# A change to a kernel

A Trainium2 kernel in raw Bass. Each change is traced through the code before it is run; then its result is given, and at the end why.

## The inputs

From the reference program:

~~~python
kernel_name = 'mk_seq_preln_d1_jaxref_r4_9b5737'
~~~

The reference program's inputs, by name, type and shape:

~~~text
L0_attn_x: float32 [8, 1024, 256]
L0_attn_mem: float32 [64, 256]
L0_attn_wq: float32 [256, 256]
L0_attn_wk: float32 [256, 256]
L0_attn_wv: float32 [256, 256]
L0_attn_wo: float32 [256, 256]
L0_attn_w1: float32 [1024, 256]
L0_attn_b1: float32 [1024]
L0_attn_w2: float32 [256, 1024]
L0_attn_b2: float32 [256]
L0_attn_lin1: float32 [256, 256]
L0_attn_lin2: float32 [256, 256]
L0_attn_alpha: float32 []
L0_attn_theta: float32 []
L0_ffn_gate_w: float32 [8, 256]
L0_ffn_gate_b: float32 [8]
L0_ffn_W1: float32 [8, 256, 1024]
L0_ffn_b1: float32 [8, 1024]
L0_ffn_W2: float32 [8, 1024, 256]
L0_ffn_b2: float32 [8, 256]
~~~

## The kernel

This version passes the check below. Parts that the changes do not touch are left out, as marked.

~~~python
import numpy as np
import concourse.bass as bass
from concourse import mybir
from concourse.alu_op_type import AluOpType as ALU
from contextlib import ExitStack
F32 = mybir.dt.float32
F32R = mybir.dt.float32r
BF16 = mybir.dt.bfloat16
I32 = mybir.dt.int32
U16 = mybir.dt.uint16
ACTF = mybir.ActivationFunctionType
AX = mybir.AxisListType
P = 128
B, S, D = 8, 1024, 256
HID = 1024
HEADS, DH = 4, 64
NMEM = 64
NT = B * S
NBLK = NT // P
GRP = 4
NGRP = NBLK // GRP
NPAIR = NBLK // 2
KC = D // P
HC = HID // P
E, TOPK = 8, 2
# ... lines 26 to 32 left out
NPR = 3
T = GRP * P
SIZES = [GRP] * (NBLK // GRP)
NCH = len(SIZES)
NZ = 3
# ... lines 38 to 59 left out
    def at(self, *key):
        n = self.count.get(key if len(key) > 1 else key[0], 0)
        return self.sem, self.base + n * self.step if n else 0
# ... lines 63 to 68 left out
        self.engine, self.seen = engine, {}
    def wait_ge(self, sem, value):
        if value > self.seen.get(sem.num, 0):
            self.engine.wait_ge(sem, value)
            self.seen[sem.num] = value
# ... lines 74 to 85 left out
        self.keys = [sb(f"keys_{k}", [P, KC * 9 * P], F32R) for k in ("h", "l")]
# ... lines 87 to 154 left out
def attention_phase(nc, io, sems, shared, next_xT, next_b1, oT_out):
    with ExitStack() as ctx:
        made = []
        def sb(name, shape, dt=F32):
            return ctx.enter_context(nc.sbuf_tensor(name, shape, dt))
        def ps(name, shape, dt=F32):
            return ctx.enter_context(nc.psum_tensor(name, shape, dt))
        def signal(name, events, step=1):
            made.append(Signal(sems, name, events, step))
            return made[-1]
        pr = [sb(f"prob{i}", [P, HEADS, 2 * P]) for i in range(NPR)]
# ... lines 166 to 169 left out
        neg_half = sb("neg_half", [P, GRP])
# ... lines 171 to 175 left out
        w1h, w1l = shared.w1
# ... lines 177 to 200 left out
        use = bank_order()
        turn = {u: n for n, u in enumerate(use)}
        kinds = {k: [u[1:] for u in use if u[0] == k] for k in ("x", "qk", "v", "o")}
# ... lines 204 to 225 left out
        exp_made, pt_high, av_full = (signal(n, turns) for n in ("exp_made", "pt_high", "av_full"))
        out_full, w1_high, w2T_high = signal("out_full", kinds["o"]), signal("w1_high", range(4)), signal("w2T_high", range(2))
        half_set, rstd_made = signal("half_set", [0]), signal("rstd_made", groups)
        xT_low, prob_made = signal("xT_low", kinds["x"]), signal("prob_made", turns)
# ... lines 230 to 246 left out
        def bank(*u):
            return ps_p[turn[u] % 3]
        def freed(*u):
            n = turn[u] - 3
            if n < 0:
                return half_set.sem, 0
            kind, *key = use[n]
            return {"x": xT_high, "qk": qk_low, "v": v_low, "o": out_full}[kind].at(*key)
# ... lines 255 to 349 left out
        def scalar(e):
# ... lines 351 to 387 left out
            def soft(g):
                p, sm = pr[g % NPR], small[g % NPR]
# ... lines 390 to 436 left out
        def vector(e):
# ... lines 438 to 491 left out
            def maxima(g):
                p, sm, mask = pr[g % NPR], small[g % NPR], place(g)[2]
# ... lines 494 to 504 left out
            def invert(g):
                sm = small[g % NPR]
# ... lines 507 to 551 left out
        def gpsimd(e):
# ... lines 553 to 564 left out
            def normalise(g):
                p, sm = pr[g % NPR], small[g % NPR]
# ... lines 567 to 698 left out
def gradient_banks():
    z = [("z", g, i) for g in range(TILES) for i in range(2)]
    out = [("hT", g, i) for g in range(2) for i in range(2)] + [("pred", 0), ("dT", 0)]
    for p in range(1, PAIRS):
# ... lines 703 to 710 left out
        g1 = [("g1", p - 1, t) for t in range(4)]
# ... lines 712 to 723 left out
def final_part(C):
    return C, len(parts_of(C)) - 1
# ... lines 726 to 731 left out
def gradient_phase(nc, io, sems, shared, halves, g1, g2, b1n, b2n, first_xT, b1_in, oT_out, chunk_in):
    with ExitStack() as ctx:
        made = []
        def sb(name, shape, dt=F32):
            return ctx.enter_context(nc.sbuf_tensor(name, shape, dt))
        def ps(name, shape, dt=F32):
            return ctx.enter_context(nc.psum_tensor(name, shape, dt))
        def signal(name, events, step=1):
            made.append(Signal(sems, name, events, step))
            return made[-1]
# ... lines 742 to 744 left out
        w1h, w1l = shared.w1
        w2Th, w2Tl = shared.w2T()
        w2h, w2l = sb("w2_h", [P, KC, HID], F32R), sb("w2_l", [P, KC, HID], F32R)
# ... lines 748 to 774 left out
        kinds = {k: [u[1:] if len(u) > 2 else u[1] for u in z_use + other_use if u[0] == k]
                 for k in ("z", "hT", "pred", "dT", "dh", "g2", "g1")}
        tiles, pairs = range(TILES), range(PAIRS)
        cols = [slice(0, 512), slice(512, 1024)]
# ... lines 779 to 786 left out
        z_done, hT_done, pred_done, dT_done, dh_done, g2_done, g1_done = (
# ... lines 788 to 801 left out
        xT_low, xn_low = signal("g_xT_low", pairs), signal("g_xn_low", pairs)
        w2_low = signal("w2_low", range(2))
# ... lines 804 to 811 left out
        w2_high = signal("w2_high", range(2))
# ... lines 813 to 817 left out
        def bank(*u):
            return banks[turn[u] % ZBANKS if u[0] == "z" else ZBANKS + turn[u] % (8 - ZBANKS)]
        def freed(*u):
            if u[0] == "z":
                n = turn[u] - ZBANKS
                return rest_made.at(*z_use[n][1:]) if n >= 0 else bits_set.at(turn[u])
            n = turn[u] - (8 - ZBANKS)
            if n < 0:
                return zeroed.sem, 0
            kind, *key = other_use[n]
            return {"hT": hT_low, "pred": dp_made, "dT": dp_low, "dh": dz_half,
                    "g2": g2_added, "g1": g1_added}[kind].at(*key)
# ... lines 830 to 838 left out
        def tensor(e):
# ... lines 840 to 847 left out
            def transpose_h(p, b):
                g = 2 * p + b
                for half in range(2):
                    acc = bank("hT", g, half)
# ... lines 852 to 857 left out
            def predict(p):
                N, acc = blocks_of(p) * P, bank("pred", p)
# ... lines 860 to 870 left out
            def transpose_d(p):
                acc = bank("dT", p)
# ... lines 873 to 886 left out
            def accumulate_w2(p, t):
                n, acc = blocks_of(p), bank("g2", p, t)
# ... lines 889 to 953 left out
        def scalar(e):
            act = Engine(e)
            def round_xT(p):
                N = blocks_of(p) * P
# ... lines 958 to 965 left out
            def seed(n):
                if n < len(z_use):
                    _, g, i = z_use[n]
# ... lines 969 to 1010 left out
            def round_dT(p):
                N = blocks_of(p) * P
# ... lines 1013 to 1103 left out
        def vector(e):
            dve = Engine(e)
            def rest_xT(p):
                N = blocks_of(p) * P
# ... lines 1108 to 1139 left out
            def residual(p):
                s, N, acc = p % 2, blocks_of(p) * P, bank("pred", p)
                dve.wait_ge(*pred_done.at(p))
                dve.wait_ge(*b2_in.at(0))
                dve.wait_ge(*oT_in[s].at(p))
                dve.wait_ge(*dT_done.at(p - 1))
                dve.wait_ge(*dT_low.at(p - 1))
                for m in range(KC):
                    i = e.scalar_tensor_tensor(
                        dpf[:, m, 0:N], acc[:, m * 2 * P:m * 2 * P + N], b2c[:, m:m + 1], oT_f[s][:, m, 0:N],
                        ALU.add, ALU.subtract, accum_out=db2[:, m, p:p + 1])
                i.then_inc(*dp_made(p))
                if p == NPAIR:
                    dve.wait_ge(*dp_made.at(p))
                    dve.wait_ge(*scale_in.at(0))
                    for m in range(KC):
                        i = e.tensor_tensor(dpf[:, m, 0:N], dpf[:, m, 0:N], row_scale[:], ALU.mult)
                    i.then_inc(*mem_scaled(0))
                    dve.wait_ge(*mem_scaled.at(0))
                    for m in range(KC):
                        i = e.tensor_reduce(db2[:, m, p:p + 1], dpf[:, m, 0:N], AX.X, ALU.add)
                    i.then_inc(*mem_scaled(1))
            def rest_dT(p):
                N = blocks_of(p) * P
# ... lines 1164 to 1182 left out
                e.tensor_tensor(dst, bank("g2", p, t)[:], dst, ALU.add).then_inc(*g2_added(p, t))
# ... lines 1184 to 1188 left out
                e.tensor_tensor(dst, bank("g1", p, t)[:], dst, ALU.add).then_inc(*g1_added(p, t))
# ... lines 1190 to 1199 left out
                e.scalar_tensor_tensor(dst, bank("g2", NPAIR, t)[:], rates[:, 3:4], dst, ALU.mult, ALU.add).then_inc(*g2_added(NPAIR, t))
# ... lines 1201 to 1204 left out
                e.scalar_tensor_tensor(dst, bank("g1", NPAIR, t)[:], rates[:, 3:4], dst, ALU.mult, ALU.add).then_inc(*g1_added(NPAIR, t))
# ... lines 1206 to 1427 left out
    for C in range(NCH):
# ... lines 1429 to 1431 left out
def merge_phase(nc, io, sems, shared, routed, halves, g1, g2, b1n, b2n, chunk_in, first_w1, first_w2):
    with ExitStack() as ctx:
        made = []
        def sb(name, shape, dt=F32):
            return ctx.enter_context(nc.sbuf_tensor(name, shape, dt))
        def ps(name, shape, dt=F32):
            return ctx.enter_context(nc.psum_tensor(name, shape, dt))
        def signal(name, events, step=1, new=False):
            made.append(Signal(sems, name, events, step, new))
            return made[-1]
        w1h, w1l = shared.w1
        w2h, w2l = routed.w2
# ... lines 1444 to 1447 left out
        earlier, ones = sb("m_before", [P, P], BF16), sb("m_ones", [P, P], BF16)
        experts = sb("expert_ids", [P, E])
        neg_half = sb("m_neg_half", [P, GRP])
# ... lines 1451 to 1458 left out
        hh, hl = sb("m_hh", [P, HC, T], F32R), sb("m_hl", [P, HC, T], F32R)
        om = sb("memT", [P, KC, T])
        omh, oml = (t[:, 2 * KC * D:2 * KC * D + KC * T].rearrange("p (k t) -> p k t", k=KC) for t in shared.keys)
        ga, gb = sb("gate1", [P, KC, T]), sb("gate2", [P, KC, T])
        x1 = [sb("x1_0", [P, GRP, D]), shared.oT[:].rearrange("p (j d) -> p j d", j=GRP)]
# ... lines 1464 to 1472 stand in the diff
        pos_e, pos = sb("router_pos_e", [P, TOPK, GRP, E]), sb("router_pos", [P, TOPK, GRP])
        keep = sb("router_keep", [P, TOPK, GRP])
        slots, slots2 = sb("router_slot", [P, TOPK, GRP]), sb("router_slot2", [P, TOPK, GRP])
        sidx = routed.slot
        tokens = sb("token_numbers", [P, NBLK])
        ps_z = [ps(f"m_ps_z{i}", [P, T]) for i in range(NZ)]
# ... lines 1479 to 1481 left out
        ps_l, ps_c = ps_s[:, 0:GRP * E], ps_s[:, GRP * E:]
        x_v = io["x"].rearrange("(b p) d -> p b d", p=P)
        x1_v = io["out"].rearrange("(b p) d -> p b d", p=P)
        use = merge_banks()
        turn = {u: n for n, u in enumerate(use)}
        kinds = {k: [u[1:] for u in use if u[0] == k] for k in ("gate1", "gate2", "om")}
        chunks = range(NCH)
# ... lines 1489 to 1497 left out
        z_done = signal("m_z_done", hidden_of)
        gate1_done, gate2_done, om_done = (signal(f"m_{k}_done", kinds[k]) for k in ("gate1", "gate2", "om"))
        merged_T, x2T_done, logits_done = (signal(n, tails) for n in ("merged_T", "x2T_done", "logits_done"))
        counts_done = signal("counts_done", chunks)
        h_made, h_low_last = signal("m_h_made", hidden_of), signal("m_h_low_last", chunks)
        xT_low, oT_low = signal("m_xT_low", chunks[1:]), signal("m_oT_low", chunks)
        lin_low, w2_low = signal("lin_low", range(2)), signal("m_w2_low", range(2))
        om_low = signal("m_om_low", kinds["om"])
        term1 = signal("m_term1", chunks)
# ... lines 1507 to 1522 stand in the diff
        rstd_made = signal("m_rstd_made", tails)
        def bank(*u):
            return ps_o[turn[u] % 2]
        def freed(*u):
            n = turn[u] - 2
# ... lines 1528 to 1534 stand in the diff
        def low_made(C, t):
            return h_low_last.at(C) if t == HC - 1 else h_low.at(C, t)
        def tensor(e):
            pe = Engine(e)
            def hidden(C, t):
                mc, N = slice(t * P, (t + 1) * P), SIZES[C] * P
                pe.wait_ge(*xT_low.at(C))
                pe.wait_ge(*h_made.at(*earlier_hidden(C, t, NZ)))
                matmul_split(e, ps_z[(HC * C + t) % NZ][:, 0:N], [(w1h[:, k, mc], w1l[:, k, mc]) for k in range(KC)],
                             [(xTh[:, k, 0:N], xTl[:, k, 0:N]) for k in range(KC)]).then_inc(*z_done(C, t))
            def gate1(C):
                (wh, wl), N = lin[0], SIZES[C] * P
                for m in range(KC):
# ... lines 1548 to 1551 left out
                    matmul_split(e, bank("gate1", C, m)[:, 0:N], [(wh[:, k, mc], wl[:, k, mc]) for k in range(KC)],
                                 [(oTh[:, k, 0:N], oTl[:, k, 0:N]) for k in range(KC)]).then_inc(*gate1_done(C, m))
            def gate2(C):
                (wh, wl), N = lin[1], SIZES[C] * P
                for m in range(KC):
                    mc = slice(m * P, (m + 1) * P)
                    pe.wait_ge(*om_low.at(C, 1))
                    pe.wait_ge(*lin_low.at(1))
                    pe.wait_ge(*freed("gate2", C, m))
                    matmul_split(e, bank("gate2", C, m)[:, 0:N], [(wh[:, k, mc], wl[:, k, mc]) for k in range(KC)],
                                 [(omh[:, k, 0:N], oml[:, k, 0:N]) for k in range(KC)]).then_inc(*gate2_done(C, m))
            def gate2_part(C, n):
                (wh, wl), cols = lin[1], columns(parts_of(C)[n])
                acc = bank("gate2", C, n)[:].rearrange("p (m t) -> p m t", m=KC)
                pe.wait_ge(*om_low.at(C, 1))
                pe.wait_ge(*freed("gate2", C, n))
                for m in range(KC):
                    mc = slice(m * P, (m + 1) * P)
                    i = matmul_split(e, acc[:, m], [(wh[:, k, mc], wl[:, k, mc]) for k in range(KC)],
                                     [(omh[:, k, cols], oml[:, k, cols]) for k in range(KC)])
                i.then_inc(*gate2_done(C, n))
            def memory_out(C, m, half):
                mc, ks, N = slice(m * P, (m + 1) * P), range(4 * half, 4 * half + 4), SIZES[C] * P
                for k in ks:
                    pe.wait_ge(*low_made(C, k))
                pe.wait_ge(*w2_low.at(1))
                if half == 0:
                    pe.wait_ge(*freed("om", C, m))
# ... lines 1580 to 1583 left out
            def residual(C, n):
                blocks = parts_of(C)[n]
                pe.wait_ge(*merged.at(C, n))
                pe.wait_ge(*ident_in.at(0))
                pe.wait_ge(*x2T_full.at(*final_part(C - 1)))
                for j in range(blocks.start, blocks.stop):
                    for m in range(KC):
                        i = e.transpose(ps_r[:, j, m * P:(m + 1) * P], ga[:, m, j * P:(j + 1) * P], ident[:])
                i.then_inc(*merged_T(C, n))
# ... lines 1593 to 1600 left out
            def router(C, n):
# ... lines 1602 to 1604 left out
                pe.wait_ge(*placed.at(C - 1, 1))
                for j in range(blocks.start, blocks.stop):
                    for k in range(KC):
# ... lines 1608 to 1614 stand in the diff
                for j in range(SIZES[C] + 1):
                    out = ps_c[:, j * n_hot:(j + 1) * n_hot].rearrange("p (k x) -> p k x", x=E)
                    top_i = min(j, SIZES[C] - 1)
# ... lines 1618 to 1620 left out
            for C in chunks:
                tail, sent = C >= 1, C >= 2
# ... lines 1623 to 1632 left out
                gate1(C)
# ... lines 1634 to 1638 left out
                if tail:
                    transpose_x2(C - 1, 0)
# ... lines 1641 to 1656 stand in the diff
                r = (HC * C + t) % NZ
                act.wait_ge(*z_done.at(C, t))
                e.activation(sig[r][:, 0:SIZES[C] * P], ps_z[r][:, 0:SIZES[C] * P], ACTF.Sigmoid, bias=b1n[:, t:t + 1]).then_inc(*sig_made(C, t))
            def round_hidden(C, t):
                act.wait_ge(*h_made.at(C, t))
                act.wait_ge(*om_done.at(C - 1, 1))
                e.activation(hh[:, t, 0:SIZES[C] * P], hf[(HC * C + t) % NZ][:, 0:SIZES[C] * P], ACTF.Copy).then_inc(*h_high(C, t))
            def gate1(C, m):
                act.wait_ge(*merged_T.at(*final_part(C - 1)))
                act.wait_ge(*gate1_done.at(C, m))
                e.activation(ga[:, m, 0:SIZES[C] * P], bank("gate1", C, m)[:, 0:SIZES[C] * P], ACTF.Sigmoid).then_inc(*gate1_made(C, m))
            def gate2_part(C, n):
                acc = bank("gate2", C, n)[:].rearrange("p (m t) -> p m t", m=KC)
                act.wait_ge(*merged.at(*final_part(C - 1)))
                act.wait_ge(*gate2_done.at(C, n))
                e.activation(gb[:, :, columns(parts_of(C)[n])], acc, ACTF.Sigmoid).then_inc(*gate2_made(C, n))
            def gate2(C):
                act.wait_ge(*merged.at(*final_part(C - 1)))
                for m in range(KC):
                    act.wait_ge(*gate2_done.at(C, m))
                    e.activation(gb[:, m, 0:SIZES[C] * P], bank("gate2", C, m)[:, 0:SIZES[C] * P], ACTF.Sigmoid).then_inc(*gate2_made(C, m))
# ... lines 1678 to 1688 stand in the diff
                e.activation(xTh[:, :, 0:SIZES[C] * P], xT_f[C % 2][:, :, 0:SIZES[C] * P], ACTF.Copy).then_inc(*xT_high(C))
            def round_oT(C):
                act.wait_ge(*oT_in[C % 2].at(C, final_pair(C)))
                act.wait_ge(*gate1_done.at(C - 1, 1))
                e.activation(oTh[:, :, 0:SIZES[C] * P], oT[C % 2][:, :, 0:SIZES[C] * P], ACTF.Copy).then_inc(*oT_high(C))
            def round_lin(n):
                act.wait_ge(*lin_in[n].at(0))
                e.activation(lin[n][0][:], lin_f[n][:], ACTF.Copy).then_inc(*lin_high(n))
            def round_w2(k):
                r = slice(4 * k, 4 * k + 4)
                e.activation(w2h[:, r], g2[:, r], ACTF.Copy).then_inc(*w2_high(k))
            def copy_x2T(C, n):
                blocks = parts_of(C)[n]
                dst = x2T[:].rearrange("p m (j t) -> p m j t", t=P)[:, :, blocks]
                src = ps_r[:].rearrange("p j (m t) -> p m j t", m=KC)[:, :, blocks]
                act.wait_ge(*x2T_done.at(C, n))
# ... lines 1705 to 1713 stand in the diff
                hidden(C, 1)
                round_hidden(C, 0)
                if tail:
                    gate2(C - 1)
# ... lines 1718 to 1734 left out
                gate1(C, 0)
                round_hidden(C, 7)
                gate1(C, 1)
                if C == 0:
                    round_lin(1)
# ... lines 1740 to 1745 stand in the diff
                    copy_x2T(C - 1, 0)
# ... lines 1747 to 1766 stand in the diff
                r = (HC * C + t) % NZ
                dve.wait_ge(*sig_made.at(C, t))
                dve.wait_ge(*low_made(*earlier_hidden(C, t, NZ)))
                N = SIZES[C] * P
                e.scalar_tensor_tensor(hf[r][:, 0:N], ps_z[r][:, 0:N], b1n[:, t:t + 1], sig[r][:, 0:N], ALU.add, ALU.mult).then_inc(*h_made(C, t))
            def rest_hidden(C, t):
                dve.wait_ge(*h_high.at(C, t))
                N = SIZES[C] * P
                e.tensor_tensor(hl[:, t, 0:N], hf[(HC * C + t) % NZ][:, 0:N], hh[:, t, 0:N], ALU.subtract).then_inc(*h_low_last(C))
            def first_term(C):
                dve.wait_ge(*gate1_made.at(C, 1))
                e.tensor_tensor(ga[:], ga[:], oT[C % 2][:], ALU.mult).then_inc(*term1(C))
# ... lines 1779 to 1784 stand in the diff
                dve.wait_ge(*term1.at(C))
# ... lines 1786 to 1793 stand in the diff
                e.tensor_tensor(xTl[:, :, 0:N], xT_f[C % 2][:, :, 0:N], xTh[:, :, 0:N], ALU.subtract).then_inc(*xT_low(C))
            def rest_oT(C):
                dve.wait_ge(*oT_high.at(C))
                N = SIZES[C] * P
                e.tensor_tensor(oTl[:, :, 0:N], oT[C % 2][:, :, 0:N], oTh[:, :, 0:N], ALU.subtract).then_inc(*oT_low(C))
            def rest_lin(n):
                dve.wait_ge(*lin_high.at(n))
                e.tensor_tensor(lin[n][1][:], lin_f[n][:], lin[n][0][:], ALU.subtract).then_inc(*lin_low(n))
            def rest_w2(k):
                r = slice(4 * k, 4 * k + 4)
                dve.wait_ge(*w2_high.at(k))
                e.tensor_tensor(w2l[:, r], g2[:, r], w2h[:, r], ALU.subtract).then_inc(*w2_low(k))
            def residual(C, n):
                s, blocks = C % 2, parts_of(C)[n]
                dve.wait_ge(*merged_T.at(C, n))
                dve.wait_ge(*x_in[s].at(C))
                dve.wait_ge(*x1_out[s].at(C - 2))
                dve.wait_ge(*x2_made.at(*final_part(C - 2)))
                e.tensor_tensor(x1[s][:, blocks], ps_r[:, blocks], x_t[s][:, blocks], ALU.add).then_inc(*x1_made(C, n))
# ... lines 1813 to 1828 left out
            def norm_apply(C, n):
# ... lines 1830 to 1833 left out
                for j in range(blocks.start, blocks.stop):
                    i = e.tensor_scalar(z[:, j, 0:D], y[:, j], mv[:, j, 0:1], rstd[:, 1, j:j + 1], ALU.subtract, ALU.mult)
                i.then_inc(*x2_made(C, n))
                dve.wait_ge(*tokens_in.at(0))
                dve.wait_ge(*const_set.at(3))
                e.tensor_copy(z[:, blocks, D], tokens[:, C * GRP + blocks.start:C * GRP + blocks.stop]).then_inc(*numbered(C, n))
            def router(C):
                n, wide = SIZES[C], [P, SIZES[C], E]
# ... lines 1842 to 1882 stand in the diff
                dve.wait_ge(*const_set.at(2))
                dve.wait_ge(*placed.at(C - 1, 7))
                for k in range(TOPK):
                    src = ps_c[:, 0:n * n_hot].rearrange("p (j k x) -> p j k x", k=TOPK, x=E)[:, :, k]
                    i = e.tensor_tensor(pos_e[:, k, 0:n], src, counts[:, k].unsqueeze(1).broadcast_to(wide), ALU.add)
                i.then_inc(*placed(C, 0))
                dve.wait_ge(*placed.at(C, 0))
                e.tensor_tensor(counts[:], counts[:], ps_c[:, n * n_hot:(n + 1) * n_hot].rearrange("p (k x) -> p k x", x=E),
                                ALU.add).then_inc(*placed(C, 1))
                e.tensor_tensor(pos_e[:, :, 0:n], pos_e[:, :, 0:n], hot[:, :, 0:n], ALU.mult).then_inc(*placed(C, 2))
                dve.wait_ge(*placed.at(C, 2))
                e.tensor_reduce(pos[:, :, 0:n], pos_e[:, :, 0:n], AX.X, ALU.add).then_inc(*placed(C, 3))
                dve.wait_ge(*placed.at(C, 3))
                e.tensor_scalar(keep[:, :, 0:n], pos[:, :, 0:n], float(CAP), None, ALU.is_lt).then_inc(*placed(C, 4))
                e.scalar_tensor_tensor(slots[:, :, 0:n], idf[:, :, 0:n], float(CAP), pos[:, :, 0:n], ALU.mult, ALU.add).then_inc(*placed(C, 5))
                dve.wait_ge(*placed.at(C, 4))
                e.tensor_scalar(slots2[:, :, 0:n], keep[:, :, 0:n], -OUTSIDE, OUTSIDE, ALU.mult, ALU.add).then_inc(*placed(C, 6))
                dve.wait_ge(*placed.at(C, 6))
                for k in range(TOPK):
# ... lines 1902 to 1913 stand in the diff
                    second_term(C - 1, 0)
                hidden(C, 2)
                if tail:
                    merge(C - 1, 0)
# ... lines 1918 to 1924 stand in the diff
                        rest_oT(0)
                    if (C, t) == (0, 4):
                        rest_lin(0)
                    if (C, t) == (0, 5):
                        rest_w2(0)
                hidden(C, 6)
                if C == 0:
                    rest_w2(1)
# ... lines 1933 to 1942 left out
                if tail:
                    norm_stats(C - 1, 0)
                    norm_apply(C - 1, 0)
                if C + 1 < NCH:
                    rest_xT(C + 1)
# ... lines 1948 to 1959 stand in the diff
            for n in range(2):
                residual(NCH - 1, n)
# ... lines 1962 to 1979 stand in the diff
                pool.wait_ge(*h_high.at(C, t))
                N = SIZES[C] * P
                e.tensor_tensor(hl[:, t, 0:N], hf[(HC * C + t) % NZ][:, 0:N], hh[:, t, 0:N], ALU.subtract).then_inc(*h_low(C, t))
            def root(C, n):
                blocks = parts_of(C)[n]
                pool.wait_ge(*var_made.at(C, n))
                pool.wait_ge(*const_set.at(1))
                e.tensor_tensor(rstd[:, 1, blocks], rstd[:, 0, blocks], neg_half[:, blocks], ALU.pow).then_inc(*rstd_made(C, n))
# ... lines 1988 to 2056 left out
def expert_phase(nc, io, sems, shared, routed, s1, s2, w1_in, w2_in):
    with ExitStack() as ctx:
        made = []
        def sb(name, shape, dt=F32):
            return ctx.enter_context(nc.sbuf_tensor(name, shape, dt))
        def ps(name, shape, dt=F32):
            return ctx.enter_context(nc.psum_tensor(name, shape, dt))
        def signal(name, events, step=1, new=False):
            made.append(Signal(sems, name, events, step, new))
            return made[-1]
        ident, b1 = routed.ident, sb("e_b1", [P, E, HC])
        b2 = sb("e_b2", [P, E, D])
        w1h, w1l = shared.w1
        w2h, w2l = routed.w2
# ... lines 2071 to 2079 left out
        ps_z = [ps(f"e_ps_z{i}", [P, 2, 512]) for i in range(2)]
# ... lines 2081 to 2086 left out
        ups = [(i, t) for i in rounds for t in range(HC)]
        halves_of = [(i, k) for i in rounds for k in range(2)]
# ... lines 2089 to 2091 left out
        slots_in = [signal(f"slots_in{i}", range(i or 2, ROUNDS, 2), 16) for i in range(2)]
        first_in = [signal(f"first_slots_in{b}", [0], 16) for b in range(SB)]
        rows_in, rows_out = (signal(n, rows_of, 16, new=True) for n in ("token_rows_in", "token_rows_out"))
# ... lines 2095 to 2101 stand in the diff
        xT_high, h_full = signal("e_xT_high", groups_of), signal("e_h_full", ups)
        cleared = signal("e_cleared", [0])
        def before(i, t, n):
            return ups[HC * i + t - n] if HC * i + t >= n else (-1, 0)
        def final_group(i):
            return i, len(groups[i]) - 1
# ... lines 2108 to 2117 left out
        def tensor(e):
            pe = Engine(e)
            def transpose_slots(i, n):
                bs, out = groups[i][n], slots_bank(i, n)
                pe.wait_ge(*slots_in[i % 2].at(i))
                if i:
                    pe.wait_ge(*(xT_low.at(i, n - 1) if n else xT_low.at(*final_group(i - 1))))
# ... lines 2125 to 2127 left out
                    for m in range(KC):
                        x = e.transpose(out[:, (a * KC + m) * P:(a * KC + m + 1) * P], xs[i % 2][:, b, m * P:(m + 1) * P], ident[:])
# ... lines 2130 to 2139 stand in the diff
                x.then_inc(*up_done(i, t))
            def down(i, b, half):
                rows_b, ks, out = slice(b * P, (b + 1) * P), range(4 * half, 4 * half + 4), turn(i, b)
# ... lines 2143 to 2146 left out
                pe.wait_ge(*w2_low.at(i, half))
                x = matmul_split(e, out, [(hh[:, k, rows_b], hl[:, k, rows_b]) for k in ks],
# ... lines 2149 to 2154 stand in the diff
                for t in range(HC):
                    up(i, t)
# ... lines 2157 to 2201 left out
        def vector(e):
            dve = Engine(e)
            def rest_w1(i):
                for k in range(KC):
                    dve.wait_ge(*w1_high.at(i, k))
# ... lines 2207 to 2213 stand in the diff
                dve.wait_ge(*slots_in[i % 2].at(i))
                if i == 0:
# ... lines 2216 to 2218 left out
                e.tensor_scalar(empty[:], x[:, :, D], 0.0, OUTSIDE, ALU.is_equal, ALU.mult).then_inc(*empty_made(i))
                dve.wait_ge(*empty_made.at(i))
                dve.wait_ge(*rows_out.at(i - 2, SB - 1))
                e.scalar_tensor_tensor(token[i % 2][:], x[:, :, D], -1.0, empty[:], ALU.add, ALU.add).then_inc(*token_made(i))
# ... lines 2223 to 2229 left out
            def up(i, t):
# ... lines 2231 to 2235 left out
                e.tensor_tensor(hl[:, t], h[:], hh[:, t], ALU.subtract).then_inc(*h_low(i, t))
            def add_bias(i, b):
# ... lines 2238 to 2240 left out
                e.scalar_tensor_tensor(rows[:, b], b2[:, i % E], prob[i % 2][:, b:b + 1], rows[:, b],
                                       ALU.mult, ALU.add).then_inc(*rows_made(i, b))
            def weigh(i, b):
                dve.wait_ge(*y_done.at(i, b))
# ... lines 2245 to 2250 stand in the diff
            for i in rounds:
                for t in range(HC):
                    up(i, t)
                    if i and t in (1, 3):
                        rest_w2(i, t // 2)
# ... lines 2256 to 2258 left out
                weigh(i, 0)
# ... lines 2260 to 2334 left out
def build(nc, io):
# ... lines 2336 to 2339 left out
    with ExitStack() as ctx:
        def sb(name, shape, dt=F32):
            return ctx.enter_context(nc.sbuf_tensor(name, shape, dt))
        sems = Semaphores(nc, ctx)
        shared = Shared(sb)
# ... lines 2345 to 2349 left out
        g1, g2 = sb("new_w1T", [P, KC, HID]), sb("new_w2T", [P, HC, D])
        b1n, b2n = sb("new_b1", [P, HC]), sb("new_b2", [P, KC])
# ... lines 2352 to 2399 left out
~~~

## The check

Each version is built for the chip and then run in the instruction-level simulator with its race detector on. The run must end, and the outputs must be finite and agree with the reference within bounds. A version can fail by a data race, a semaphore race, a deadlock, NaN or inf, wrong values, a read of memory that it has not written, or a refusal by the build. The simulator fills memory that was never written with NaN and refuses most reads of bytes that still belong to an earlier tile. The race detector takes semaphore waits and drains, with what follows from them, as order. Queue order serves between TensorE's matmuls and transposes, except in the row-tile case below; on another engine it does not order a compute instruction's write after an earlier compute instruction's read, whatever the distance. It also counts as data races, when nothing orders them, two engines on one PSUM bank and 32-partition quadrant, reads included; two matmuls from different row tiles of one tiling mode into one bank and quadrant; and two Pool instructions in which different Q7 cores both read or both write the same 16 partitions, the cores being counted from each operand's start partition. A wait on an engine's compute instruction covers its earlier compute instructions. Most reads of SBUF or PSUM bytes last written under another tensor's name are refused, padding included.

## Change 1, to the kernel above

~~~diff
--- before.py
+++ after.py
@@ -1464,9 +1464,10 @@
         x2 = routed.rows
         x2T = sb("xn2T", [P, KC, T])
         stats, mv, rstd = sb("m_stats", [P, GRP, 6]), sb("m_mv", [P, GRP, 2]), sb("m_rstd", [P, 2, GRP])
-        lg, pr = sb("logits", [P, GRP, E]), sb("router_probs", [P, GRP, E])
-        mx, sm = sb("router_max", [P, GRP]), sb("router_sum", [P, 2, GRP])
-        top = sb("router_top", [P, GRP, 8])
+        lg, below, pr = sb("logits", [P, GRP, E]), sb("logits_below", [P, GRP, E + TOPK]), sb("router_probs", [P, GRP, E + TOPK])
+        sm = sb("router_sum", [P, 2, GRP])
+        top, top_p = sb("router_top", [P, GRP, 8]), sb("router_top_p", [P, GRP, TOPK])
+        spare = sb("m_spare", [P, 1])
         idx = sb("router_idx", [P, GRP, 8], mybir.dt.uint32)
         idf = sb("router_idf", [P, TOPK, GRP])
         hot = sb("router_hot", [P, TOPK, GRP, E], BF16)
@@ -1507,16 +1508,18 @@
         term2, merged, x1_made = (signal(f"m_{n}", tails) for n in ("term2", "merged", "x1_made"))
         stat_made, aggr_made, var_made, x2_made, numbered = (
             signal(f"m_{n}", tails) for n in ("stat", "aggr", "var", "x2", "numbered"))
-        lg_made, lg_max, lg_shifted = (signal(f"m_{n}", chunks) for n in ("lg", "lg_max", "lg_shifted"))
-        chosen = signal("m_chosen", [(C, n) for C in chunks for n in range(7)])
+        lg_made, lg_top = (signal(f"m_{n}", chunks) for n in ("lg", "lg_top"))
+        shifted = signal("m_shifted", [(C, n) for C in chunks for n in range(2)])
+        chosen = signal("m_chosen", [(C, n) for C in chunks for n in range(3)])
+        weighed = signal("m_weighed", [(C, n) for C in chunks for n in range(3)])
         placed = signal("m_placed", [(C, n) for C in chunks for n in range(8)])
         earlier_made = signal("earlier_made", [0])
         sig_made, h_high = signal("m_sig_made", hidden_of), signal("m_h_high", hidden_of)
         xT_high, oT_high = signal("m_xT_high", chunks[1:]), signal("m_oT_high", chunks)
         lin_high, w2_high = signal("lin_high", range(2)), signal("m_w2_high", range(2))
         gate1_made, gate2_made = signal("gate1_made", kinds["gate1"]), signal("gate2_made", kinds["gate2"])
-        om_high = signal("m_om_high", kinds["om"])
-        e_w1_high, e_w2_high = signal("m_e_w1_high", range(KC)), signal("m_e_w2_high", range(2))
+        om_high, om_full = signal("m_om_high", kinds["om"]), signal("m_om_full", kinds["om"])
+        e_w1_high = signal("m_e_w1_high", range(KC))
         x2T_full, exp_made = signal("x2T_full", tails), signal("m_exp_made", chunks)
         const_set = signal("m_const_set", range(4))
         h_low = signal("m_h_low", [(C, t) for C, t in hidden_of if t < HC - 1])
@@ -1528,7 +1531,7 @@
             if n < 0:
                 return const_set.sem, 0
             kind, *key = use[n]
-            return {"gate1": gate1_made, "gate2": gate2_made, "om": om_high}[kind].at(*key)
+            return {"gate1": gate1_made, "gate2": gate2_made, "om": om_full}[kind].at(*key)
         def earlier_hidden(C, t, n):
             i = HC * C + t - n
             return hidden_of[i] if i >= 0 else (-1, 0)
@@ -1608,7 +1611,7 @@
                         i = e.matmul(ps_l[:, j * E:(j + 1) * E], x2T[:, k, j * P:(j + 1) * P], gate[:, k], start=k == 0, stop=k == KC - 1)
                 i.then_inc(*logits_done(C, n))
             def dispatch(C):
-                pe.wait_ge(*chosen.at(C, 6))
+                pe.wait_ge(*chosen.at(C, 2))
                 pe.wait_ge(*earlier_made.at(0))
                 pe.wait_ge(*const_set.at(0))
                 pe.wait_ge(*lg_made.at(C))
@@ -1641,16 +1644,23 @@
                 memory_out(C, 1, 1)
                 if tail:
                     router(C - 1, 0)
+            def keep_busy(n):
+                for _ in range(n):
+                    e.matmul(ps_z[0][:], shared.keys[0][:, 0:P], shared.keys[0][:, 0:512], start=True, stop=True)
             for n in range(2):
                 gate2_part(NCH - 1, n)
-            for n in range(2):
-                residual(NCH - 1, n)
             dispatch(NCH - 2)
+            residual(NCH - 1, 0)
+            keep_busy(2)
+            residual(NCH - 1, 1)
+            keep_busy(12)
             for n in range(2):
                 transpose_x2(NCH - 1, n)
             for n in range(2):
                 router(NCH - 1, n)
+            keep_busy(4)
             dispatch(NCH - 1)
+            keep_busy(32)
         def scalar(e):
             act = Engine(e)
             def hidden(C, t):
@@ -1678,11 +1688,10 @@
             def memory_out(C, m):
                 N, acc = SIZES[C] * P, bank("om", C, m)
                 act.wait_ge(*om_done.at(C, m))
-                act.wait_ge(*term2.at(*final_part(C - 1)))
-                act.wait_ge(*om_low.at(C - 1, m))
-                e.activation(om[:, m, 0:N], acc[:, 0:N], ACTF.Identity, bias=b2n[:, m:m + 1])
                 act.wait_ge(*gate2_done.at(C - 1, 1))
                 e.activation(omh[:, m, 0:N], acc[:, 0:N], ACTF.Identity, bias=b2n[:, m:m + 1]).then_inc(*om_high(C, m))
+                act.wait_ge(*term2.at(*final_part(C - 1)))
+                e.activation(om[:, m, 0:N], acc[:, 0:N], ACTF.Identity, bias=b2n[:, m:m + 1]).then_inc(*om_full(C, m))
             def round_xT(C):
                 act.wait_ge(*chunk_in[C % 2].at(C, final_pair(C)))
                 act.wait_ge(*z_done.at(C - 1, HC - 1))
@@ -1705,9 +1714,9 @@
                 act.wait_ge(*logits_done.at(*final_part(C - 1)))
                 e.activation(dst, src, ACTF.Copy).then_inc(*x2T_full(C, n))
             def exponent(C):
-                act.wait_ge(*lg_shifted.at(C))
-                act.wait_ge(*chosen.at(C - 1, 4))
-                e.activation(pr[:, 0:SIZES[C]], lg[:, 0:SIZES[C]], ACTF.Exp).then_inc(*exp_made(C))
+                act.wait_ge(*shifted.at(C, 1))
+                act.wait_ge(*weighed.at(C - 1, 2))
+                e.activation(pr[:, 0:SIZES[C]], below[:, 0:SIZES[C]], ACTF.Exp).then_inc(*exp_made(C))
             for C in chunks:
                 tail = C >= 1
                 hidden(C, 0)
@@ -1740,6 +1749,11 @@
                 if C + 1 < NCH:
                     round_xT(C + 1)
                 memory_out(C, 0)
+                if C == NCH - 1:
+                    for k in range(KC):
+                        act.wait_ge(*first_w1.at(0))
+                        act.wait_ge(*z_done.at(NCH - 1, HC - 1))
+                        e.activation(w1h[:, k], g1[:, k], ACTF.Copy).then_inc(*e_w1_high(k))
                 if C + 1 < NCH:
                     round_oT(C + 1)
                 if tail:
@@ -1747,20 +1761,18 @@
                 memory_out(C, 1)
                 if tail:
                     exponent(C - 1)
+            act.wait_ge(*const_set.at(1))
+            e.activation(spare[:], neg_half[:, 0:1], ACTF.Sigmoid)
             for n in range(2):
                 gate2_part(NCH - 1, n)
-            for k in range(KC):
-                act.wait_ge(*first_w1.at(0))
-                act.wait_ge(*z_done.at(NCH - 1, HC - 1))
-                e.activation(w1h[:, k], g1[:, k], ACTF.Copy).then_inc(*e_w1_high(k))
-            for n in range(2):
-                copy_x2T(NCH - 1, n)
-            exponent(NCH - 1)
             for k in range(2):
                 r = slice(4 * k, 4 * k + 4)
                 act.wait_ge(*first_w2.at(0))
                 act.wait_ge(*om_done.at(NCH - 1, 1))
-                e.activation(w2h[:, r], g2[:, r], ACTF.Copy).then_inc(*e_w2_high(k))
+                e.activation(w2h[:, r], g2[:, r], ACTF.Copy)
+            for n in range(2):
+                copy_x2T(NCH - 1, n)
+            exponent(NCH - 1)
         def vector(e):
             dve = Engine(e)
             def hidden(C, t):
@@ -1779,6 +1791,7 @@
             def second_term(C, n):
                 cols = columns(parts_of(C)[n])
                 dve.wait_ge(*gate2_made.at(C, n if C == NCH - 1 else 1))
+                dve.wait_ge(*om_full.at(C, 1))
                 e.tensor_tensor(gb[:, :, cols], gb[:, :, cols], om[:, :, cols], ALU.mult).then_inc(*term2(C, n))
             def merge(C, n):
                 cols = columns(parts_of(C)[n])
@@ -1786,8 +1799,10 @@
                 dve.wait_ge(*term2.at(C, n))
                 e.tensor_tensor(ga[:, :, cols], ga[:, :, cols], gb[:, :, cols], ALU.add).then_inc(*merged(C, n))
             def rest_om(C, m):
+                N = SIZES[C] * P
                 dve.wait_ge(*om_high.at(C, m))
-                e.tensor_tensor(oml[:, m, 0:SIZES[C] * P], om[:, m, 0:SIZES[C] * P], omh[:, m, 0:SIZES[C] * P], ALU.subtract).then_inc(*om_low(C, m))
+                e.scalar_tensor_tensor(oml[:, m, 0:N], bank("om", C, m)[:, 0:N], b2n[:, m:m + 1], omh[:, m, 0:N],
+                                       ALU.add, ALU.subtract).then_inc(*om_low(C, m))
             def rest_xT(C):
                 dve.wait_ge(*xT_high.at(C))
                 N = SIZES[C] * P
@@ -1842,41 +1857,47 @@
                 src = ps_l.rearrange("p (j x) -> p j x", x=E)
                 dve.wait_ge(*logits_done.at(*final_part(C)))
                 dve.wait_ge(*gate_b_in.at(0))
-                dve.wait_ge(*lg_shifted.at(C - 1))
+                dve.wait_ge(*chosen.at(C - 1, 0))
+                dve.wait_ge(*shifted.at(C - 1, 0))
                 e.tensor_tensor(lg[:, 0:n], src[:, 0:n], gate_b[:].unsqueeze(1).broadcast_to(wide), ALU.add).then_inc(*lg_made(C))
                 dve.wait_ge(*lg_made.at(C))
-                e.tensor_reduce(mx[:, 0:n], lg[:, 0:n], AX.X, ALU.max).then_inc(*lg_max(C))
-                dve.wait_ge(*lg_max.at(C))
+                dve.wait_ge(*shifted.at(C - 1, 1))
+                for j in range(n):
+                    i = e.max(top[:, j], lg[:, j])
+                i.then_inc(*lg_top(C))
+            def shift(C):
+                n, best = SIZES[C], top[:, 0:SIZES[C], 0:1]
+                dve.wait_ge(*lg_top.at(C))
                 dve.wait_ge(*exp_made.at(C - 1))
-                e.tensor_tensor(lg[:, 0:n], lg[:, 0:n], mx[:, 0:n].unsqueeze(2).broadcast_to(wide), ALU.subtract).then_inc(*lg_shifted(C))
-            def choose(C):
-                n, wide = SIZES[C], [P, SIZES[C], E]
+                e.tensor_tensor(below[:, 0:n, 0:E], lg[:, 0:n], best.broadcast_to([P, n, E]), ALU.subtract).then_inc(*shifted(C, 0))
+                e.tensor_tensor(below[:, 0:n, E:], top[:, 0:n, 0:TOPK], best.broadcast_to([P, n, TOPK]), ALU.subtract).then_inc(*shifted(C, 1))
+            def weigh(C):
+                n = SIZES[C]
                 dve.wait_ge(*exp_made.at(C))
-                e.tensor_reduce(sm[:, 0, 0:n], pr[:, 0:n], AX.X, ALU.add).then_inc(*chosen(C, 0))
-                dve.wait_ge(*chosen.at(C, 0))
-                e.reciprocal(sm[:, 1, 0:n], sm[:, 0, 0:n]).then_inc(*chosen(C, 1))
-                dve.wait_ge(*chosen.at(C, 1))
-                e.tensor_tensor(pr[:, 0:n], pr[:, 0:n], sm[:, 1, 0:n].unsqueeze(2).broadcast_to(wide), ALU.mult).then_inc(*chosen(C, 2))
-                dve.wait_ge(*chosen.at(C, 2))
+                e.tensor_reduce(sm[:, 0, 0:n], pr[:, 0:n, 0:E], AX.X, ALU.add).then_inc(*weighed(C, 0))
+                dve.wait_ge(*weighed.at(C, 0))
+                e.reciprocal(sm[:, 1, 0:n], sm[:, 0, 0:n]).then_inc(*weighed(C, 1))
+                dve.wait_ge(*weighed.at(C, 1))
                 dve.wait_ge(*placed.at(C - 1, 7))
-                for j in range(n):
-                    i = e.max(top[:, j], pr[:, j])
-                i.then_inc(*chosen(C, 3))
+                e.tensor_tensor(top_p[:, 0:n], pr[:, 0:n, E:], sm[:, 1, 0:n].unsqueeze(2).broadcast_to([P, n, TOPK]),
+                                ALU.mult).then_inc(*weighed(C, 2))
             def choose_experts(C):
                 n, wide = SIZES[C], [P, SIZES[C], E]
-                dve.wait_ge(*chosen.at(C, 3))
+                dve.wait_ge(*lg_top.at(C))
                 for j in range(n):
-                    i = e.max_index(idx[:, j], top[:, j], pr[:, j])
-                i.then_inc(*chosen(C, 4))
-                dve.wait_ge(*chosen.at(C, 4))
-                e.tensor_copy(idf[:, :, 0:n], idx[:, 0:n, 0:TOPK].rearrange("p j k -> p k j")).then_inc(*chosen(C, 5))
-                dve.wait_ge(*chosen.at(C, 5))
+                    i = e.max_index(idx[:, j], top[:, j], lg[:, j])
+                i.then_inc(*chosen(C, 0))
+                dve.wait_ge(*chosen.at(C, 0))
+                dve.wait_ge(*placed.at(C - 1, 5))
+                e.tensor_copy(idf[:, :, 0:n], idx[:, 0:n, 0:TOPK].rearrange("p j k -> p k j")).then_inc(*chosen(C, 1))
+                dve.wait_ge(*chosen.at(C, 1))
                 dve.wait_ge(*experts_in.at(0))
                 dve.wait_ge(*counts_done.at(C - 1))
+                dve.wait_ge(*placed.at(C - 1, 2))
                 for k in range(TOPK):
                     i = e.tensor_tensor(hot[:, k, 0:n], experts[:].unsqueeze(1).broadcast_to(wide),
                                         idf[:, k, 0:n].unsqueeze(2).broadcast_to(wide), ALU.is_equal)
-                i.then_inc(*chosen(C, 6))
+                i.then_inc(*chosen(C, 2))
             def dispatch(C):
                 n, wide = SIZES[C], [P, SIZES[C], E]
                 dve.wait_ge(*counts_done.at(C))
@@ -1902,12 +1923,11 @@
                     dve.wait_ge(*routed.landed(k, C - 2))
                 e.tensor_tensor(sidx[C % 2][:, :, 0:n], slots[:, :, 0:n], slots2[:, :, 0:n], ALU.add)
                 dve.wait_ge(*const_set.at(3))
-                e.tensor_tensor(x2[C % 3][:, 0:n, D + 1:D + 1 + TOPK], top[:, 0:n, 0:TOPK],
+                dve.wait_ge(*weighed.at(C, 2))
+                e.tensor_tensor(x2[C % 3][:, 0:n, D + 1:D + 1 + TOPK], top_p[:, 0:n],
                                 keep[:, :, 0:n].rearrange("p k j -> p j k"), ALU.mult).then_inc(*placed(C, 7))
             for C in chunks:
                 tail, sent = C >= 1, C >= 2
-                if tail:
-                    first_term(C - 1)
                 hidden(C, 0)
                 hidden(C, 1)
                 if tail:
@@ -1918,7 +1938,7 @@
                 for t in (3, 4, 5):
                     hidden(C, t)
                     if sent and t == 3:
-                        choose(C - 2)
+                        weigh(C - 2)
                     if sent and t == 4:
                         choose_experts(C - 2)
                     if (C, t) == (0, 3):
@@ -1948,12 +1968,16 @@
                 rest_om(C, 0)
                 if C + 1 < NCH:
                     rest_oT(C + 1)
+                first_term(C)
+                if C == NCH - 1:
+                    for k in range(KC):
+                        dve.wait_ge(*e_w1_high.at(k))
+                        e.tensor_tensor(w1l[:, k], g1[:, k], w1h[:, k], ALU.subtract)
                 rest_om(C, 1)
                 if tail:
                     router(C - 1)
-            choose(NCH - 2)
+                    shift(C - 1)
             choose_experts(NCH - 2)
-            first_term(NCH - 1)
             for n in range(2):
                 second_term(NCH - 1, n)
                 merge(NCH - 1, n)
@@ -1962,18 +1986,13 @@
                 norm_stats(NCH - 1, n)
             for n in range(2):
                 norm_apply(NCH - 1, n)
+            weigh(NCH - 2)
             dispatch(NCH - 2)
             router(NCH - 1)
-            choose(NCH - 1)
             choose_experts(NCH - 1)
+            shift(NCH - 1)
+            weigh(NCH - 1)
             dispatch(NCH - 1)
-            for k in range(KC):
-                dve.wait_ge(*e_w1_high.at(k))
-                e.tensor_tensor(w1l[:, k], g1[:, k], w1h[:, k], ALU.subtract)
-            for k in range(2):
-                r = slice(4 * k, 4 * k + 4)
-                dve.wait_ge(*e_w2_high.at(k))
-                e.tensor_tensor(w2l[:, r], g2[:, r], w2h[:, r], ALU.subtract)
         def gpsimd(e):
             pool = Engine(e)
             def rest_hidden(C, t):
@@ -2095,7 +2114,7 @@
         xT_done, up_done, y_done = signal("e_xT_done", groups_of), signal("up_done", ups), signal("e_y_done", rows_of)
         rows_made = signal("e_rows_made", rows_of)
         empty_made, token_made, prob_made = (signal(n, rounds) for n in ("empty_made", "token_made", "prob_made"))
-        w1_low, w2_low = signal("e_w1_low", halves_of[2:]), signal("e_w2_low", halves_of[2:])
+        w1_low, w2_low = signal("e_w1_low", halves_of[2:]), signal("e_w2_low", halves_of)
         xT_low, h_high, h_low = signal("e_xT_low", groups_of), signal("e_h_high", ups), signal("e_h_low", ups)
         y_made = signal("y_made", rows_of)
         w1_high, w2_high = signal("e_w1_high", halves_of[2:]), signal("e_w2_high", halves_of[2:])
@@ -2130,10 +2149,10 @@
                 x.then_inc(*xT_done(i, n))
             def up(i, t):
                 mc, out = slice(t * P, (t + 1) * P), ps_z[t % 2]
-                pe.wait_ge(*xT_low.at(*final_group(i)))
                 pe.wait_ge(*w1_low.at(i, KC - 1))
                 pe.wait_ge(*h_full.at(*before(i, t, 2)))
                 for s in range(2):
+                    pe.wait_ge(*xT_low.at(*((0, 1) if (i, s) == (0, 0) else final_group(i))))
                     cols = slice(s * HALF, (s + 1) * HALF)
                     x = matmul_split(e, out[:, s, 0:HALF], [(w1h[:, k, mc], w1l[:, k, mc]) for k in range(KC)],
                                      [(xh[:, k, cols], xl[:, k, cols]) for k in range(KC)])
@@ -2149,6 +2168,8 @@
                                  [(w2h[:, k], w2l[:, k]) for k in ks], half == 0, half == 1)
                 if half:
                     x.then_inc(*y_done(i, b))
+            for _ in range(8):
+                e.matmul(ps_z[0][:, 0], w1h[:, 0, 0:P], w1h[:, 0, 0:512], start=True, stop=True)
             for n in range(len(groups[0])):
                 transpose_slots(0, n)
             for i in rounds:
@@ -2207,7 +2228,8 @@
                     e.tensor_tensor(w1l[:, k], s1[:, k], w1h[:, k], ALU.subtract).then_inc(*w1_low(i, k))
             def rest_w2(i, k):
                 r = slice(4 * k, 4 * k + 4)
-                dve.wait_ge(*w2_high.at(i, k))
+                if i:
+                    dve.wait_ge(*w2_high.at(i, k))
                 e.tensor_tensor(w2l[:, r], s2[:, r], w2h[:, r], ALU.subtract).then_inc(*w2_low(i, k))
             def slot_tokens(i):
                 x = xs[i % 2]
@@ -2245,6 +2267,8 @@
                 dve.wait_ge(*rows_made.at(i, b))
                 dve.wait_ge(*rows_out.at(i - 1, SB - 1))
                 e.scalar_tensor_tensor(ys[:, b], turn(i, b), prob[i % 2][:, b:b + 1], rows[:, b], ALU.mult, ALU.add).then_inc(*y_made(i, b))
+            for k in range(2):
+                rest_w2(0, k)
             for n in range(len(groups[0])):
                 rest_slots(0, n)
             slot_tokens(0)
~~~

### Trace

1. The hunks in diff order.
 - Merge buffers: `mx` goes; `below`, `top_p`, `spare` are added and `pr` widens to E+2.
 - Signals: `chosen` shrinks to 3 events; `lg_top`, `shifted`, `weighed`, `om_full` are new; `e_w2_high` goes.
 - `freed`: an "om" bank of `ps_o` now counts as free at `om_full`.
 - PE `dispatch` waits `chosen.at(C, 2)`.
 - PE end: `keep_busy` matmuls into `ps_z[0]`; `dispatch(NCH - 2)` moves ahead of `residual`.
 - ACT `memory_out`: `omh` comes first with `om_high`, then `om` with `om_full`; the wait on `om_low.at(C - 1, m)` goes.
 - ACT `exponent`: reads `below`, writes `pr`.
 - ACT end: w1 rounding moves into the last chunk, w2 rounding loses its signal, and a `spare` sigmoid is added.
 - DVE `second_term` waits `om_full`. `rest_om` reads `bank("om", C, m)` instead of `om`.
 - DVE router splits into router/shift/weigh/choose_experts; `first_term` moves; the low halves of w1 move.
 - Expert phase: `w2_low` covers round 0, `xT_low` is waited per half, 8 warm-up matmuls are added, `rest_w2(0, k)` runs at the start.

2. Space and operands. `below` adds 4*10*4 = 160 bytes per partition, `pr` 32, `top_p` 32, `spare` 4, less 16 for `mx`; growth is small. The new `rest_om` has one PSUM tensor input, one SBUF tensor input and a `[P,1]` scalar. The Trainium skill's PSUM page allows VectorE one tensor input from PSUM, so the operand is legal. `ps_z[0][:]` is [P,512] fp32, one bank.

3. `keep_busy` into `ps_z[0]`. NCH = 16, so chunk 15 uses `ps_z[(120 + t) % 3]`; slot 0 is used at t = 0, 3, 6. Could the matmul meet a DVE or ACT read of t = 6? PE `memory_out(15, ...)` waits `low_made(15, 6)`, that is `h_low(15, 6)`; Pool makes it after `h_high(15, 6)`, and ACT makes that after `h_made(15, 6)`, itself after `sig_made`. Both readers are finished, which closes it. The contents of `keys[0][:, 0:512]` depend on the definition of `lin`, which is left out.

4. WAR on `omh`. The old wait on `om_low(C-1, m)` is gone. ACT still waits `gate2_done.at(C - 1, 1)`. PE issued those matmuls after `pe.wait_ge(*om_low.at(C, 1))` for that chunk, and `om_low(C-1, 1)` covers the earlier DVE `rest_om(C-1, 0)`. Closed by transitivity.

5. WAR on `om`. Its only reader is now `second_term`, and ACT waits `term2.at(*final_part(C - 1))`. `second_term(C)` waits `om_full.at(C, 1)`, which covers ACT's m = 0 write too. Closed.

6. The bank that `rest_om` reads. ACT, for one (C, m):
 `e.activation(omh[...], acc[:, 0:N], ...).then_inc(*om_high(C, m))`
 `act.wait_ge(*term2.at(*final_part(C - 1)))`
 `e.activation(om[...], acc[:, 0:N], ...).then_inc(*om_full(C, m))`
 DVE:
 `dve.wait_ge(*om_high.at(C, m))`
 `e.scalar_tensor_tensor(oml[...], bank("om", C, m)[:, 0:N], ...)`.
 Question: is ACT's second read of `acc` ordered with the DVE read of that same bank? `om_high` comes from the first activation only, so it releases DVE while the second one is still to start. DVE takes no wait on `om_full` before `rest_om`; the first is in `second_term(C, ...)`, later. In the other direction ACT waits only `term2` of the previous chunk, which DVE finished before `rest_om(C, m)`.

7. Trips of step 6.
 - C = 0, m = 0: the `term2` key lies before the first tail, so its wait value is 0 and the second activation follows at once. DVE's `rest_om(0, 0)` is released at the same moment. Both read all 128 partitions of `ps_o[turn % 2]`, columns 0:512.
 - C = 7, m = 1: DVE has passed `rest_oT(8)`, whose `oT_high(8)` is issued on ACT after `memory_out(7, 0)`. That orders the m = 0 ACT read before what follows `rest_oT(8)`, but `rest_om(7, 0)` stood before it. For m = 1 nothing comes after the second activation that DVE waits on before `rest_om(7, 1)`.
 - C = 15: `e_w1_high` follows `memory_out(15, 0)` on ACT, yet DVE takes it after `rest_om(15, 0)`, and ACT issues it before `memory_out(15, 1)`. Neither m is ordered.
 The PSUM page says a ScalarE read with a VectorE read on one bank and quadrant collides, the same bytes included, and the check counts reads. In the earlier code DVE read `om` in SBUF, so this pairing is new. The suspicion stands as a fault.

8. Freed bank. `freed` covers ACT's last read, not DVE's `rest_om`. Users of "om" banks next in order come from `merge_banks`, left out. `gate2` waits `om_low.at(C, 1)` itself, which covers DVE for that user.

9. Router split. `router(C)` overwrites `lg` after `chosen(C-1, 0)` and `shifted(C-1, 0)`, and `top` after `shifted(C-1, 1)`; `max_index` of C-1 is covered by `chosen(C-1, 0)`. `below` is rewritten after `exp_made(C-1)`, `pr` after `weighed(C-1, 2)`, `top_p` after `placed(C-1, 7)`, `hot` after `counts_done(C-1)` and `placed(C-1, 2)`, `idf` after `placed(C-1, 5)`. Softmax shifted by the top logit equals the old one, and the top logits' exponentials over the sum are the same probabilities. Closed.

10. Deadlock at the end of merge. PE `dispatch(14)` needs `chosen(14, 2)`; DVE gives it before `second_term(15, ...)`, needing `lg_top(14)` from the loop. DVE `weigh(14)` needs `exp_made(14)`, issued by ACT at the end of its loop after `shifted(14, 1)`. ACT `exponent(15)` needs `weighed(14, 2)`, issued before `router(15)`. DVE `first_term(15)` needs `gate1_made(15, 1)`, ahead of `memory_out(15, 0)` on ACT. No cycle shows.

11. Expert phase. `rest_w2(0, k)` makes `w2_low(0, 0)` and `(0, 1)`, matching `halves_of`; PE `down` waits on them. Which wait guards the round 1 load of `s2`, what ends one phase before the next, and which columns group (0, 1) covers against `HALF` are all in omitted lines; none is decided here.

12. Weighing. The PSUM conflict of step 6 is met from chunk 0 and recurs in every chunk, since no semaphore chain orders the two reads. It comes before anything in the tail or in the expert phase. The values would be right in order, so the forecast is a data race: ACT's second read of an `om` bank against DVE's `rest_om`.

Verdict before the run: it fails with a data race (chance of passing: 4 in 100).

### Result

The version failed with a data race.

~~~text
PsumBankConflict: PSUM bank conflict (core 0): DVE READ(m_ps_o0) and the earlier Activation READ(m_ps_o0) both use PSUM bank 3, partitions 0-31, and nothing orders them: the earlier instruction is Activation instruction #1446 and engine DVE is only synchronized with Activation instructions through #1445.
Prior Instruction I-22060 : ACT Activation out=[dt.float32@memT_set:[[1024, 128], [1, 512]]] in=[dt.float32@m_ps_o0_set:[[512, 128], [1, 512]], dt.float32@new_b2_set:[[2, 128], [1, 1]], 1, 0] func=ActivationFunctionType.Identity  update:S[b_made_62]++1
Current Instruction I-23005 : DVE TensorScalarPtr wait:S[kept_61]>=5 out=[dt.float32r@keys_l_set+1024:[[2304, 128], [1, 512]]] in=[dt.float32@m_ps_o0_set:[[512, 128], [1, 512]], dt.float32@new_b2_set:[[2, 128], [1, 1]], dt.float32r@keys_h_set+1024:[[2304, 128], [1, 512]]] op0=AluOpType.add reverse0=False op1=AluOpType.subtract reverse1=False apply_transpose=False is_tensor_scalar_addr=False is_scalar_tensor_tensor=True is_tensor_tensor_scan=False negate_second_output=False  update:S[w_high_36]++1
~~~

## Trying a fix

Steps 6 and 7 found this fault: ACT #1446 (I-22060) writes `om` from `m_ps_o0`, while DVE I-23005, `rest_om`, is ordered only through #1445. `rest_om` needs `om_full`; the freed bank of step 8 then needs `om_low`, which also covers both readers.

~~~diff
--- before.py
+++ after.py
@@ -1532,5 +1532,5 @@
                 return const_set.sem, 0
             kind, *key = use[n]
-            return {"gate1": gate1_made, "gate2": gate2_made, "om": om_full}[kind].at(*key)
+            return {"gate1": gate1_made, "gate2": gate2_made, "om": om_low}[kind].at(*key)
         def earlier_hidden(C, t, n):
             i = HC * C + t - n
@@ -1802,4 +1802,5 @@
                 N = SIZES[C] * P
                 dve.wait_ge(*om_high.at(C, m))
+                dve.wait_ge(*om_full.at(C, m))
                 e.scalar_tensor_tensor(oml[:, m, 0:N], bank("om", C, m)[:, 0:N], b2n[:, m:m + 1], omh[:, m, 0:N],
                                        ALU.add, ALU.subtract).then_inc(*om_low(C, m))
~~~

Both ACT reads now precede the DVE read, and the bank is released after all three. ACT's wait on the previous chunk's `term2` stood before `om_high` in the passing kernel, so the new DVE wait should close no cycle. `om_low` has the same keys as `om_full`. No space is added. The main risk is a second fault in the reordered tail or in the expert phase, where the reload of `s2` rests on omitted waits. Chance of passing: 73 in 100.

The patched version passed the check.

The pass confirms that the added wait orders the two reads; the patched version was not run on a chip. It cures the fault and gives up the overlap of `rest_om` with the second activation. A wait on `om_low.at(C, m)` before that activation might serve too. That `freed` needs `om_low` rests on the left-out `merge_banks`, and no run tested that hunk alone; for `gate2` the order already stood.

## Why change 1 failed

The deciding rule is in the check: two engines on one PSUM bank and 32-partition quadrant need an order, reads included. The Trainium skill's PSUM page measured a ScalarE read with a VectorE read as `PSUM_COLLISION`, status 1004, mostly with wrong data, so a chip would be harmed where the reads overlap (not run). Before the change `rest_om` read `om` in SBUF.

The trace in hindsight. The forecast was right. Step 6 decided it, and step 7 rightly found no order for m = 0 or m = 1. The message confirms m = 0; m = 1 of the failing version was not reported.

Step 8 left open the reuse of a bank after `rest_om`, because `merge_banks` is left out. The runs do not settle it for the failing version: the patched version takes `om_low` in `freed`, which orders every user that waits on it after the DVE read.

Step 3 on the key contents and step 11 rested on left-out lines. The patch touches neither, and the patched version passes the check with those lines as they are.

To carry over. When a consumer is moved from an SBUF copy to the PSUM bank itself, check that each access of another engine to that bank and quadrant, reads included, is ordered either before or after the consumer's own. A semaphore from an earlier one of several accesses does not order the later ones.
